# A change to a kernel

A Trainium2 kernel in raw Bass. Each change is traced through the code before it is run; then its result is given, and at the end why.

## The inputs

From the reference program:

~~~python
kernel_name = 'mk_macaron_d1_jaxref_r4_58a9b8'
_drawn_inputs = setup_inputs
def setup_inputs(seed: int=0):
    np.random.seed(seed)
    _w = jnp.asarray
    def _L0_attn_setup():
        import jax, jax.numpy as jnp
        import numpy as np
        B, S, D, H = (4, 2048, 256, 16)
        DH = D // H
        key = jax.random.key(seed)
        ks = jax.random.split(key, 11)
        sc = 0.02
        return {'x': jax.random.normal(ks[0], (B, S, D), dtype=jnp.float32), 'Wp': jax.random.normal(ks[1], (D, D), dtype=jnp.float32) * sc, 'bp': jnp.zeros((D,), dtype=jnp.float32), 'Wq': jax.random.normal(ks[2], (D, D), dtype=jnp.float32) * sc, 'bq': jnp.zeros((D,), dtype=jnp.float32), 'Wk': jax.random.normal(ks[3], (D, D), dtype=jnp.float32) * sc, 'bk': jnp.zeros((D,), dtype=jnp.float32), 'Wv': jax.random.normal(ks[4], (D, D), dtype=jnp.float32) * sc, 'bv': jnp.zeros((D,), dtype=jnp.float32), 'Wo': jax.random.normal(ks[5], (D, D), dtype=jnp.float32) * sc, 'bo': jnp.zeros((D,), dtype=jnp.float32)}
    _L0_attn_in = _L0_attn_setup()
    def _L0_ffn_setup():
        import jax, jax.numpy as jnp
        import numpy as np
        B, S, D = (4, 512, 256)
        O = 256
        E = 8
        K = 2
        key = jax.random.key(seed)
        k1, k2, k3, k4, k5 = jax.random.split(key, 5)
        scale = 1.0 / np.sqrt(D)
        x = jax.random.normal(k1, (B, S, D), dtype=jnp.float32)
        We = jax.random.uniform(k2, (E, D, O), dtype=jnp.float32, minval=-scale, maxval=scale)
        be = jax.random.uniform(k3, (E, O), dtype=jnp.float32, minval=-scale, maxval=scale)
        Wg = jax.random.uniform(k4, (D, E), dtype=jnp.float32, minval=-scale, maxval=scale)
        bg = jax.random.uniform(k5, (E,), dtype=jnp.float32, minval=-scale, maxval=scale)
        return {'x': x, 'We': We, 'be': be, 'Wg': Wg, 'bg': bg}
    _L0_ffn_in = _L0_ffn_setup()
    _d = {'L0_attn_x': _L0_attn_in['x'], 'L0_attn_Wp': _L0_attn_in['Wp'], 'L0_attn_bp': _L0_attn_in['bp'], 'L0_attn_Wq': _L0_attn_in['Wq'], 'L0_attn_bq': _L0_attn_in['bq'], 'L0_attn_Wk': _L0_attn_in['Wk'], 'L0_attn_bk': _L0_attn_in['bk'], 'L0_attn_Wv': _L0_attn_in['Wv'], 'L0_attn_bv': _L0_attn_in['bv'], 'L0_attn_Wo': _L0_attn_in['Wo'], 'L0_attn_bo': _L0_attn_in['bo'], 'L0_ffn_We': _L0_ffn_in['We'], 'L0_ffn_be': _L0_ffn_in['be'], 'L0_ffn_Wg': _L0_ffn_in['Wg'], 'L0_ffn_bg': _L0_ffn_in['bg']}
    _x0 = _d['L0_attn_x']
    _d['L0_attn_x'] = jax.random.normal(jax.random.fold_in(jax.random.key(seed), 1), (4, 2048, 256), dtype=_x0.dtype)
    del _x0
    return _d
def setup_inputs(seed=0):
    import zlib
    import numpy as np
    out = dict(_drawn_inputs(seed))
    spreads = {'L0_attn_bp': (0.0, 0.381),
     'L0_attn_bq': (0.0, 2.0),
     'L0_attn_bk': (0.0, 2.0),
     'L0_attn_bv': (0.0, 0.1),
     'L0_attn_bo': (0.0, 0.1)}
    factors = {'L0_attn_Wq': 22.068, 'L0_attn_Wk': 8.0}
    for name, (base, spread) in spreads.items():
        noise = np.random.default_rng([zlib.crc32(name.encode()), seed]).standard_normal(out[name].shape)
        drawn = base * np.exp(spread * noise) if base else spread * noise
        out[name] = jnp.asarray(drawn.astype(out[name].dtype))
    for name, factor in factors.items():
        out[name] = (out[name] * factor).astype(out[name].dtype)
    return out
~~~

## The kernel

This version passes the check below. Parts that the changes do not touch are left out, as marked.

~~~python
import concourse.bass as bass
from concourse import mybir
from contextlib import ExitStack
INPUTS = ["L0_attn_x", "L0_attn_Wp", "L0_attn_bp", "L0_attn_Wq", "L0_attn_bq", "L0_attn_Wk", "L0_attn_bk",
          "L0_attn_Wv", "L0_attn_bv", "L0_attn_Wo", "L0_attn_bo", "L0_ffn_We", "L0_ffn_be", "L0_ffn_Wg", "L0_ffn_bg"]
B, S, D, H, E = 4, 2048, 256, 16, 8
DH = D // H
PART = 128
TILES = B * S // PART
ROWS = S // TILES
KB = D // PART
PAIRS = TILES // 2
GROUPS = TILES // 2
BANK = 512
EPS = 1e-5
LOWEST_STEP, LAST_STEP = -1, GROUPS + 3
GATE_OPS = 14
RSTD_OPS = 4
ATTN_OPS = 16
MOVES = 2 * B
RESIDUAL_SUMS = 3
class Step:
    def __init__(self, const, reg=None):
        self.const, self.reg = const, reg
    def __add__(self, k):
        return Step(self.const + k, self.reg)
    def __sub__(self, k):
        return Step(self.const - k, self.reg)
    @property
    def slot(self):
        return self.const % 2
    def within(self, count):
        return self.reg is not None or 0 <= self.const < count
    def times(self, per, plus=0):
        value = per * self.const + plus
        return value if self.reg is None else self.reg * (2 * per) + value
def await_(eng, sem, value):
    if not isinstance(value, int) or value > 0:
        eng.wait_ge(sem, value)
def run_steps(eng, body):
    for s in range(LOWEST_STEP, LAST_STEP + 1):
        body(Step(s))
def build(nc, x, Wp, bp, Wq, bq, Wk, bk, Wv, bv, Wo, bo, We, be, Wg, bg, out):
    f32, f32r, u32 = mybir.dt.float32, mybir.dt.float32r, mybir.dt.uint32
    ACT, ALU, AX = mybir.ActivationFunctionType, mybir.AluOpType, mybir.AxisListType
    FFN1, FFN2 = 0, 1
    NF = 2
    LN1, LN2, LN3 = range(3)
    TA, TB, TO, TD = range(4)
    T_OF_LN = {LN1: TA, LN2: TB, LN3: TD}
    T_OF_FFN = {FFN1: TA, FFN2: TD}
    with ExitStack() as ctx:
        def sb(name, shape, dt=f32):
            return ctx.enter_context(nc.sbuf_tensor(name, shape, dt))
        def pb(name):
            return ctx.enter_context(nc.psum_tensor(name, [PART, BANK], f32))
        def sem(name):
            return ctx.enter_context(nc.semaphore(name))
# ... lines 59 to 123 left out
        mix_bank = [pb(f"mix_bank{b}") for b in range(2)]
        t_bank = {TO: tr_bank[0], TB: tr_bank[0], TA: tr_bank[1], TD: tr_bank[1]}
        flat_bank, logit_bank = tr_bank[1][0:NF * 2 * E, 0:2 * PART], tr_bank[1][:, 2 * PART:4 * PART]
        gateT_bank, proj_bank = tr_bank[0], tr_bank[1]
# ... lines 128 to 142 left out
        hi_done = [sem(f"hi_done{i}") for i in range(4)]
        lo_done = [sem(f"lo_done{i}") for i in range(4)]
        flat_done, flat_copied = sem("flat_done"), sem("flat_copied")
        logits_done, gate_ops, second_done = sem("logits_done"), sem("gate_ops"), sem("second_done")
        gateT_done, gateT_copied = sem("gateT_done"), sem("gateT_copied")
        bias_done = [sem(f"bias_done{f}") for f in range(NF)]
        bias_copied = [sem(f"bias_copied{f}") for f in range(NF)]
# ... lines 150 to 163 left out
        def gates_of(s):
            return slice(0 if (s + 1).within(PAIRS) else 2, 4 if (s - 4).within(GROUPS) else 2)
        def gate_round(f, n):
            return n if f == FFN1 else n + 5
        @block.sync
        def _(sp):
# ... lines 170 to 177 left out
            def body(s):
                if s.reg is None and s.const == 1:
                    for moved, source, done, value, arrived in (
                            (moved_qk[:], qk[:, 0:2], qk_copied, 2, qk_moved),
# ... lines 182 to 190 left out
                if a.within(GROUPS):
                    sp.wait_ge(sum_done[FFN2], a.times(2 * RESIDUAL_SUMS, 2 * RESIDUAL_SUMS))
                    if a.reg is None and a.const == GROUPS - 1:
                        sp.dma_start(out_tiles[:, TILES - 1, :], y[:, a.slot, 0, :]).then_inc(y_stored[a.slot], 16)
                        for b in range(B):
# ... lines 196 to 211 left out
        def _(pool):
# ... lines 213 to 233 left out
            for f in range(NF):
                pool.dma_start(bg_col[2 * E * f:2 * E * f + E, 0:1], bg.rearrange("(e o) -> e o", o=1)).then_inc(small_loaded, 16)
            def rstd_step(ln, n):
                done = rstd_done[ln]
                def after(k):
                    pool.wait_ge(done, n.times(RSTD_OPS, k))
                pool.wait_ge(stat_done[ln], n.times(4, 4))
                await_(pool, normed_done[ln], n.times(2))
                nc.gpsimd.tensor_tensor(var_eps[:, ln], mean_var[:, ln, :, 1], eps[:], ALU.add).then_inc(done, 1)
                nc.gpsimd.tensor_tensor(minus_mean[:, ln], mean_var[:, ln, :, 0], minus_one[:], ALU.mult).then_inc(done, 1)
                after(1)
                nc.gpsimd.tensor_tensor(rstd[:, ln], var_eps[:, ln], minus_half[:], ALU.pow).then_inc(done, 1)
                after(3)
                nc.gpsimd.tensor_tensor(shift[:, ln], minus_mean[:, ln], rstd[:, ln], ALU.mult).then_inc(done, 1)
            def base_step(f, n):
                if f == FFN1:
                    await_x(pool, n)
                else:
                    pool.wait_ge(x2_done, n.times(1, 1))
                pool.wait_ge(bias_copied[f], n.times(1, 1))
                await_(pool, sum_done[f], n.times(2 * RESIDUAL_SUMS))
                nc.gpsimd.tensor_tensor(base[:, f], (x_in if f == FFN1 else x2)[:, n.slot], bias_sum[:, f],
                                        ALU.add).then_inc(base_done[f], 1)
            def sum_step(f, n, t):
                done, first = sum_done[f], n.times(2 * RESIDUAL_SUMS, RESIDUAL_SUMS * t)
                pool.wait_ge(chain_done[f], n.times(8, 4 * t + 4))
                pool.wait_ge(scaled_done[f], n.times(4, 2 * t + 2))
                nc.gpsimd.tensor_tensor(chain_sum[:, f, t], chain_sum[:, f, t], scaled[:, f, t, 1], ALU.add).then_inc(done, 1)
                pool.wait_ge(done, n.times(2 * RESIDUAL_SUMS, RESIDUAL_SUMS * t + 1))
                pool.wait_ge(base_done[f], n.times(1, 1))
                nc.gpsimd.tensor_tensor(pool_sum[:, f, t], chain_sum[:, f, t, 0], base[:, f, t], ALU.add).then_inc(done, 1)
                pool.wait_ge(done, n.times(2 * RESIDUAL_SUMS, RESIDUAL_SUMS * t + 2))
                if f == FFN1:
                    await_(pool, normed_done[LN2], (n - 1).times(2))
                else:
                    await_(pool, y_stored[n.slot], n.times(8, -8 * n.slot))
                nc.gpsimd.tensor_tensor((x1 if f == FFN1 else y)[:, n.slot, t], pool_sum[:, f, t], chain_sum[:, f, t, 1],
                                        ALU.add).then_inc(done, 1)
            def x1_bo_step(n):
                if n.reg is None and n.const == 0:
                    pool.wait_ge(setup_dve, 7)
                await_(pool, x2_done, (n - 1).times(1))
                if n.reg is None and n.const in (2, PAIRS):
                    pool.wait_ge(x1_bo_moved, 16 * MOVES)
                if n.reg is None and n.const == PAIRS:
                    nc.gpsimd.tensor_copy(x1_bo[:, 0:2, :], moved_x1_bo[:]).then_inc(x1_bo_done, 1)
                    return
                pool.wait_ge(sum_done[FFN1], n.times(2 * RESIDUAL_SUMS, 2 * RESIDUAL_SUMS))
                nc.gpsimd.tensor_tensor(x1_bo[:, 2 * n.slot:2 * n.slot + 2, :], x1[:, n.slot],
                                        bo_all[:].unsqueeze(1).to_broadcast([PART, 2, D]), ALU.add).then_inc(x1_bo_done, 1)
            rstd_step(LN1, Step(0))
            def gather_step(n, s):
                if n.const == 2:
                    pool.wait_ge(rows_set, 1)
                await_(pool, base_done[FFN1], (s + 1).times(1, 1))
                for t in range(2):
                    j = 2 * n.const + t
                    nc.gpsimd.indirect_dma_start(
                        out=x_in[:, n.slot, t, :], out_offset=None, in_=x_rows[:, :],
                        in_offset=bass.IndirectOffsetOnAxis(ap=x_row[:, j:j + 1], axis=0)).then_inc(x_gathered[n.slot], 16)
            def fill_body(s):
                if s.const >= 0:
                    sum_step(FFN1, s, 0)
                rstd_step(LN1, s + 2)
                if s.const >= 0:
                    sum_step(FFN1, s, 1)
                    rstd_step(LN2, s)
                base_step(FFN1, s + 1)
                gather_step(s + 3, s)
                if s.const >= 1:
                    x1_bo_step(s - 1)
                if s.const == 3:
                    rstd_step(LN3, s - 3)
            def body(s):
                if s.const < 4:
                    fill_body(s)
                    return
                if s.within(PAIRS):
                    sum_step(FFN1, s, 0)
                    sum_step(FFN1, s, 1)
                    rstd_step(LN2, s)
                if (s - 4).within(GROUPS):
                    base_step(FFN2, s - 4)
                if (s - 3).within(GROUPS):
                    rstd_step(LN3, s - 3)
                if (s - 1).within(PAIRS + 1):
                    x1_bo_step(s - 1)
                if (s + 2).within(PAIRS):
                    rstd_step(LN1, s + 2)
                if (s + 1).within(PAIRS):
                    base_step(FFN1, s + 1)
                if (s - 4).within(GROUPS):
                    sum_step(FFN2, s - 4, 0)
                    sum_step(FFN2, s - 4, 1)
                if (s + 3).within(PAIRS):
                    gather_step(s + 3, s)
            run_steps(pool, body)
        @block.scalar
        def _(act):
# ... lines 333 to 337 left out
            nc.scalar.copy(wo_hi[:], tr_bank[0][:, :].rearrange("p (k n) -> p k n", k=KB)).then_inc(setup_act, 1)
            def hi_step(i, n):
                act.wait_ge(T_done[i], n.times(1, 1))
                if i in (TA, TD):
                    await_(act, bank_full[FFN1 if i == TA else FFN2], (n - 1).times(8))
                elif i == TB:
                    await_(act, v_done, n.times(1))
                else:
                    await_(act, proj_done, n.times(1))
                nc.scalar.copy(halves(i, n)[0][:].rearrange("p t k n -> p (t k n)"), t_bank[i][:, :]).then_inc(hi_done[i], 1)
# ... lines 348 to 351 left out
            def second_step(g, cs):
                act.wait_ge(gate_ops, g.times(GATE_OPS, 4))
                nc.scalar.activation(second[:, cs], margin[:, cs], ACT.Exp).then_inc(second_done, 1)
            def gateT_step(g):
                act.wait_ge(gateT_done, g.times(1, 1))
                await_(act, bias_done[FFN1], min(g.const, PAIRS) if g.reg is None else g.times(1))
                await_(act, bias_done[FFN2], (g - 5).times(1))
                nc.scalar.copy(gateT[:], gateT_bank[:, 0:PART]).then_inc(gateT_copied, 1)
            def normalise_step(ln, n):
                source = {LN1: x_in, LN2: x1, LN3: x2}[ln]
                act.wait_ge(rstd_done[ln], n.times(RSTD_OPS, RSTD_OPS))
                await_(act, T_done[T_OF_LN[ln]], n.times(1))
                for t in range(2):
                    nc.scalar.activation(normed[:, ln, t], source[:, n.slot, t], ACT.Identity,
                                         scale=rstd[:, ln, t:t + 1], bias=shift[:, ln, t:t + 1]).then_inc(normed_done[ln], 1)
            def bias_step(f, n):
                act.wait_ge(bias_done[f], n.times(1, 1))
                await_(act, base_done[f], n.times(1))
                nc.scalar.copy(bias_sum[:, f].rearrange("p t n -> p (t n)"), bias_bank[f][:, :]).then_inc(bias_copied[f], 1)
            def scale_step(f, n, t, parts=(0, 1)):
                act.wait_ge(gate_ops, gate_round(f, n).times(GATE_OPS, 12))
                for half in parts:
                    b = 2 * half
                    if half == 0:
                        await_(act, chain_done[f], (n - 1).times(8, 4 * t + 2))
                    else:
                        await_(act, sum_done[f], (n - 1).times(2 * RESIDUAL_SUMS, RESIDUAL_SUMS * t + 1))
                    act.wait_ge(bank_full[f], n.times(8, 4 * t + b + 1))
                    for j in range(2):
                        e = 2 * b + j
                        last = nc.scalar.activation(scaled[:, f, t, half, j], ffn_bank[b][:, j * D:(j + 1) * D],
                                                    ACT.Copy, scale=gate[:, 2 * f + t, e:e + 1])
                    last.then_inc(scaled_done[f], 1)
            def seed_step(n):
                if n.const == 0:
                    act.wait_ge(bias_set, 1)
                    act.wait_ge(setup_dve, 7)
                readers = [(bias_copied[FFN1], n.const + 2) if (n + 1).within(PAIRS) else (v_copied, n.const),
                           (bias_copied[FFN2], n.const - 3) if (n - 4).within(GROUPS) else (qk_copied, 2 * n.const)]
                for t, (read, value) in enumerate(readers):
                    await_(act, read, value)
                    nc.scalar.copy(mix_bank[t][:, :], bqkv[:, 0:2 * D]).then_inc(qk_seeded, 1)
            def qk_step(n, t):
                await_(act, attn_ops, (n - 2).times(ATTN_OPS, 3))
                if n.reg is None and n.const in (2, PAIRS):
                    act.wait_ge(qk_moved, 16 * MOVES)
                if n.reg is None and n.const == PAIRS:
                    nc.scalar.copy(qk[:, t], moved_qk[:, t]).then_inc(qk_copied, 1)
                    return
                act.wait_ge(qk_done, n.times(2, t + 1))
                nc.scalar.copy(qk[:, 2 * n.slot + t].rearrange("p w n -> p (w n)"), mix_bank[t][:, :]).then_inc(qk_copied, 1)
            def v_step(n):
                await_(act, attn_ops, (n - 2).times(ATTN_OPS, 14))
                if n.reg is None and n.const in (2, PAIRS):
                    act.wait_ge(v_moved, 16 * MOVES)
                if n.reg is None and n.const == PAIRS:
                    nc.scalar.copy(v[:, 0:2, :], moved_v[:]).then_inc(v_copied, 1)
                    return
                act.wait_ge(v_done, n.times(1, 1))
                nc.scalar.copy(v[:, 2 * n.slot:2 * n.slot + 2, :].rearrange("p t n -> p (t n)"),
                               mix_bank[0][:, :]).then_inc(v_copied, 1)
            def exp_step(a):
                act.wait_ge(attn_ops, a.times(ATTN_OPS, 7))
                await_(act, attn_ops, (a - 1).times(ATTN_OPS, 14))
                nc.scalar.activation(prob[:], score[:], ACT.Exp, scale=DH ** -0.5).then_inc(exp_done, 1)
            normalise_step(LN1, Step(0))
            for k in range(KB):
                act.wait_ge(we_loaded[k], 16)
# ... lines 420 to 426 left out
            for k in range(KB):
                nc.scalar.copy(wqkv_hi[:, k, 0:2 * D], ffn_bank[2 * k][:, :])
                nc.scalar.copy(wqkv_hi[:, k, 2 * D:3 * D], ffn_bank[2 * k + 1][:, 0:D]).then_inc(setup_act, 1)
            hi_step(TA, Step(0))
            act.wait_ge(setup_pe, 4)
            nc.scalar.copy(bv_wide[:], tr_bank[0][:, 0:KB * PART].rearrange("p (k n) -> p k n", k=KB)).then_inc(setup_act, 1)
            def body(s):
                ffn1, ffn2 = s.within(PAIRS), (s - 4).within(GROUPS)
                drains = s.reg is None and s.const >= PAIRS - 1
                if s.const < 4:
                    fill_body(s)
                    return
                if s.const == 4:
                    scale_step(FFN1, s, 0, (1,))
                    scale_step(FFN1, s, 1, (0,))
                    hi_step(TA, s + 1)
                    hi_step(TB, s - 1)
                    normalise_step(LN3, s - 4)
                    exp_step(s - 3)
                    scale_step(FFN1, s, 1, (1,))
                    qk_step(s - 1, 0)
                    qk_step(s - 1, 1)
                    hi_step(TD, s - 4)
                    v_step(s - 1)
                elif ffn1:
                    scale_step(FFN1, s, 0)
                    if (s + 1).within(PAIRS):
                        hi_step(TA, s + 1)
                    scale_step(FFN1, s, 1)
                flat_step(s + 1)
                if (s - 3).within(GROUPS):
                    hi_step(TO, s - 3)
                if (s - 1).within(PAIRS + 1) and s.const > 4:
                    qk_step(s - 1, 0)
# ... lines 461 to 465 left out
                if ffn2:
                    bias_step(FFN2, s - 4)
                if (s + 1).within(PAIRS):
                    bias_step(FFN1, s + 1)
                if s.within(PAIRS):
                    normalise_step(LN2, s)
                    seed_step(s)
                if ffn2:
                    scale_step(FFN2, s - 4, 0)
                if (s - 3).within(GROUPS):
                    normalise_step(LN3, s - 3)
                if (s - 3).within(GROUPS) and drains:
                    hi_step(TD, s - 3)
                if (s + 2).within(PAIRS):
                    normalise_step(LN1, s + 2)
                if (s - 2).within(GROUPS):
                    exp_step(s - 2)
                if ffn2:
                    scale_step(FFN2, s - 4, 1)
                if (s - 3).within(GROUPS) and not drains:
                    hi_step(TD, s - 3)
                if ffn1:
                    hi_step(TB, s)
            def fill_body(s):
                if s.const >= 0:
                    scale_step(FFN1, s, 0, (1,))
                    hi_step(TA, s + 1)
                if s.const >= 1:
                    hi_step(TB, s - 1)
                if s.const == 3:
                    exp_step(s - 3)
                if s.const >= 0:
                    scale_step(FFN1, s, 1)
                flat_step(s + 1)
                if s.const >= 1:
                    qk_step(s - 1, 0)
                second_step(s + 1, gates_of(s))
                normalise_step(LN1, s + 2)
                if s.const >= 1:
                    qk_step(s - 1, 1)
                    v_step(s - 1)
                scale_step(FFN1, s + 1, 0, (0,))
                if s.const == 3:
                    hi_step(TO, s - 3)
                gateT_step(s + 1)
                if s.const >= 0:
                    normalise_step(LN2, s)
                bias_step(FFN1, s + 1)
                if s.const >= 0:
                    seed_step(s)
            run_steps(act, body)
        @block.vector
        def _(dve):
            def stats_step(ln, n):
                source = {LN1: x_in, LN2: x1, LN3: x2}[ln]
                if ln == LN1:
                    await_x(dve, n)
                for t in range(2):
                    if ln == LN2:
                        dve.wait_ge(sum_done[FFN1], n.times(2 * RESIDUAL_SUMS, RESIDUAL_SUMS * (t + 1)))
                    elif ln == LN3 and t == 0:
                        dve.wait_ge(x2_done, n.times(1, 1))
                    if t == 0:
                        await_(dve, rstd_done[ln], n.times(RSTD_OPS))
                    nc.vector.bn_stats(stats[:, ln, t], source[:, n.slot, t]).then_inc(stat_done[ln], 1)
                dve.wait_ge(stat_done[ln], n.times(4, 2))
                for t in range(2):
                    nc.vector.bn_aggr(mean_var[:, ln, t], stats[:, ln, t]).then_inc(stat_done[ln], 1)
            def lo_step(i, n):
                dve.wait_ge(hi_done[i], n.times(1, 1))
                hi, lo = halves(i, n)
                nc.vector.tensor_tensor(lo[:].rearrange("p t k n -> p (t k n)"), t_bank[i][:, :],
                                        hi[:].rearrange("p t k n -> p (t k n)").bitcast(f32),
                                        ALU.subtract).then_inc(lo_done[i], 1)
            def gate_step(g, cs, part):
                ops, nf = gate_ops, cs.stop - cs.start
# ... lines 542 to 576 left out
                else:
                    after(11)
                    await_(dve, scaled_done[FFN1], min(4 * g.const, 4 * PAIRS) if g.reg is None else g.times(4))
                    await_(dve, scaled_done[FFN2], (g - 5).times(4))
                    nc.vector.tensor_tensor(gate[:, cs], hot_share[:, cs, 0], hot_share[:, cs, 1], ALU.add).then_inc(ops, 1)
                    after(12)
# ... lines 583 to 586 left out
                    nc.vector.tensor_tensor(gate_parts[:, cs, 1:4:2, :], gate[:, cs].unsqueeze(2).to_broadcast([PART, nf, 2, E]),
                                            gate_parts[:, cs, 0:4:2, :], ALU.subtract).then_inc(ops, 1)
            def chain_step(f, n, t, b):
                done = chain_done[f]
                if b == 1:
                    dve.wait_ge(gate_ops, gate_round(f, n).times(GATE_OPS, 12))
                    dve.wait_ge(scaled_done[f], n.times(4, 2 * t + 1))
                    await_(dve, sum_done[f], (n - 1).times(2 * RESIDUAL_SUMS, RESIDUAL_SUMS * (t + 1)))
                dve.wait_ge(bank_full[f], n.times(8, 4 * t + b + 1))
                for j in range(2):
                    e = 2 * b + j
                    if b == 1:
                        start = scaled[:, f, t, 0, j]
                    else:
                        start = chain_sum[:, f, t, j]
                        dve.wait_ge(done, n.times(8, 4 * t + 1 + j))
                    nc.vector.scalar_tensor_tensor(out=chain_sum[:, f, t, j], in0=ffn_bank[b][:, j * D:(j + 1) * D],
                                                   scalar=gate[:, 2 * f + t, e:e + 1], in1=start,
                                                   op0=ALU.mult, op1=ALU.add).then_inc(done, 1)
# ... lines 606 to 608 left out
            def slots_of(a, first):
                return [(2 * a.slot + first + i) % 4 for i in range(2)]
            def score_step(a):
                ops = attn_ops
                dve.wait_ge(qk_copied, a.times(2, 4))
                q_slots = slots_of(a, 1)
                for m in range(3):
                    k_slots = slots_of(a, m)
                    both = len(runs(q_slots)) == 1 and len(runs(k_slots)) == 1
                    if both:
                        last = nc.vector.tensor_tensor(prod[:, m], qk[:, q_slots[0]:q_slots[0] + 2, 0],
                                                       qk[:, k_slots[0]:k_slots[0] + 2, 1], ALU.mult)
                    else:
                        for t in range(2):
                            last = nc.vector.tensor_tensor(prod[:, m, t], qk[:, q_slots[t], 0], qk[:, k_slots[t], 1], ALU.mult)
                    last.then_inc(ops, 1)
            def score_sum_step(a):
                ops = attn_ops
                dve.wait_ge(ops, a.times(ATTN_OPS, 3))
                nc.vector.tensor_reduce(score[:].rearrange("p m h -> p (m h)"),
                                        prod[:].rearrange("p m t (h d) -> p (m t h) d", d=DH), AX.X, ALU.add).then_inc(ops, 1)
            def weights_step(a, part):
                ops = attn_ops
                def after(k):
                    dve.wait_ge(ops, a.times(ATTN_OPS, k))
                if part == 0:
                    after(4)
                    nc.vector.tensor_reduce(most[:], score[:].rearrange("p m h -> p h m"), AX.X, ALU.max).then_inc(ops, 2)
                    after(6)
                    nc.vector.tensor_tensor(score[:], score[:], most[:].unsqueeze(1).to_broadcast([PART, 3, 2 * H]),
                                            ALU.subtract).then_inc(ops, 1)
                else:
                    dve.wait_ge(exp_done, a.times(1, 1))
                    nc.vector.tensor_reduce(total[:, 0], prob[:].rearrange("p m h -> p h m"), AX.X, ALU.add).then_inc(ops, 2)
                    after(9)
                    nc.vector.reciprocal(total[:, 1], total[:, 0]).then_inc(ops, 1)
                    after(10)
                    nc.vector.tensor_tensor(prob[:], prob[:], total[:, 1].unsqueeze(1).to_broadcast([PART, 3, 2 * H]),
                                            ALU.mult).then_inc(ops, 1)
            def value_step(a):
                ops = attn_ops
                dve.wait_ge(ops, a.times(ATTN_OPS, 11))
                dve.wait_ge(v_copied, a.times(1, 2))
                for m in range(3):
                    for t0, t1, at in runs(slots_of(a, m)):
                        nt = t1 - t0
                        last = nc.vector.tensor_tensor(
                            prod[:, m, t0:t1].rearrange("p t (h d) -> p (t h) d", d=DH),
                            v[:, at].rearrange("p t (h d) -> p (t h) d", d=DH),
                            prob[:, m, t0 * H:t1 * H].unsqueeze(2).to_broadcast([PART, nt * H, DH]), ALU.mult)
                    last.then_inc(ops, 1)
            def value_sum_step(a):
                ops = attn_ops
                dve.wait_ge(ops, a.times(ATTN_OPS, 13))
                nc.vector.tensor_tensor(prod[:, 0], prod[:, 0], prod[:, 1], ALU.add).then_inc(ops, 1)
                dve.wait_ge(ops, a.times(ATTN_OPS, 15))
                await_(dve, T_done[TO], a.times(1))
                nc.vector.tensor_tensor(attn[:], prod[:, 0], prod[:, 2], ALU.add).then_inc(ops, 1)
            def x2_step(a):
                dve.wait_ge(proj_done, a.times(1, 1))
                dve.wait_ge(x1_bo_done, a.times(1, 2))
                await_(dve, base_done[FFN2], (a - 1).times(1))
                for t0, t1, at in runs(slots_of(a, 1)):
                    last = nc.vector.tensor_tensor(x2[:, a.slot, t0:t1].rearrange("p t n -> p (t n)"),
                                                   proj_bank[:, t0 * D:t1 * D],
                                                   x1_bo[:, at].rearrange("p t n -> p (t n)"), ALU.add)
                last.then_inc(x2_done, 1)
# ... lines 676 to 679 left out
            dve.wait_ge(consts_set, 1)
            stats_step(LN1, Step(0))
            dve.wait_ge(bp_loaded, 16 * KB)
            nc.vector.tensor_copy(bp_wide[:], bp_col[:].unsqueeze(2).to_broadcast([PART, KB, PART])).then_inc(setup_dve, 1)
# ... lines 684 to 711 left out
            for t in range(NF * 2):
                nc.vector.tensor_scalar(out=be_raw[:], in0=be_lo[:], scalar1=row_mask[:, 2 * t + 1:2 * t + 2],
                                        scalar2=None, op0=ALU.mult).then_inc(masks_set, 1)
                dve.wait_ge(masks_set, 2 * t + 1)
                nc.vector.scalar_tensor_tensor(out=be_rows[:, t, :], in0=be_hi[:], scalar=row_mask[:, 2 * t:2 * t + 1],
# ... lines 717 to 719 left out
            def body(s):
                ffn1, ffn2 = s.within(PAIRS), (s - 4).within(GROUPS)
                drains = s.reg is None and s.const >= PAIRS - 1
                drained = s.reg is None and s.const >= PAIRS
                if s.const < 4:
                    fill_body(s)
                    return
                if s.const == 4:
                    chain_step(FFN1, s, 0, 3)
                    chain_step(FFN1, s, 1, 1)
                    lo_step(TA, s + 1)
                    lo_step(TB, s - 1)
                    weights_step(s - 3, 1)
                    value_step(s - 3)
                    chain_step(FFN1, s, 1, 3)
                    lo_step(TD, s - 4)
                    value_sum_step(s - 3)
                elif ffn1:
                    weights_step(s - 3, 1)
                    chain_step(FFN1, s, 0, 1)
                    value_step(s - 3)
                    chain_step(FFN1, s, 0, 3)
                    if (s + 1).within(PAIRS):
                        lo_step(TA, s + 1)
                    value_sum_step(s - 3)
                    chain_step(FFN1, s, 1, 1)
                    chain_step(FFN1, s, 1, 3)
                gate_step(s + 1, gates_of(s), 0)
                if (s - 3).within(GROUPS):
                    lo_step(TO, s - 3)
                gate_step(s + 1, gates_of(s), 1)
                gate_step(s + 1, gates_of(s), 2)
                if s.within(PAIRS):
                    stats_step(LN2, s)
                if (s - 3).within(GROUPS):
                    x2_step(s - 3)
                    stats_step(LN3, s - 3)
                if (s + 2).within(PAIRS):
                    stats_step(LN1, s + 2)
                if (s - 2).within(GROUPS):
                    score_step(s - 2)
                if ffn2:
                    chain_step(FFN2, s - 4, 0, 1)
                if (s - 2).within(GROUPS):
                    score_sum_step(s - 2)
                if ffn2:
                    chain_step(FFN2, s - 4, 0, 3)
                if (s - 2).within(GROUPS):
                    weights_step(s - 2, 0)
                if (s - 3).within(GROUPS) and drains:
                    lo_step(TD, s - 3)
                if ffn2:
                    chain_step(FFN2, s - 4, 1, 1)
                if (s - 2).within(GROUPS) and drains:
                    weights_step(s - 2, 1)
                    value_step(s - 2)
                    value_sum_step(s - 2)
                if ffn2:
                    chain_step(FFN2, s - 4, 1, 3)
                if (s - 3).within(GROUPS) and not drains:
                    lo_step(TD, s - 3)
                if ffn1:
                    lo_step(TB, s)
            def fill_body(s):
                if s.const >= 0:
                    chain_step(FFN1, s, 0, 3)
                    lo_step(TA, s + 1)
                if s.const >= 1:
                    lo_step(TB, s - 1)
                if s.const == 3:
                    weights_step(s - 3, 1)
                if s.const >= 0:
                    chain_step(FFN1, s, 1, 1)
                stats_step(LN1, s + 2)
                if s.const == 3:
                    value_step(s - 3)
                if s.const >= 0:
                    chain_step(FFN1, s, 1, 3)
                gate_step(s + 1, gates_of(s), 0)
                if s.const == 3:
                    value_sum_step(s - 3)
                gate_step(s + 1, gates_of(s), 1)
                gate_step(s + 1, gates_of(s), 2)
                if s.const == 3:
                    lo_step(TO, s - 3)
                if s.const >= 0:
                    stats_step(LN2, s)
                chain_step(FFN1, s + 1, 0, 1)
                if s.const == 3:
                    x2_step(s - 3)
                    stats_step(LN3, s - 3)
                if s.const >= 2:
                    score_step(s - 2)
                    score_sum_step(s - 2)
                    weights_step(s - 2, 0)
            run_steps(dve, body)
        @block.tensor
        def _(pe):
            pe.wait_ge(ident_set, 2)
            pe.wait_ge(w_loaded, 16 * 4)
            for w in range(3):
                for ob in range(KB):
                    for mb in range(KB):
                        bank = ffn_bank[2 * mb + (w == 2)]
                        at = (w % 2) * D + ob * PART
                        nc.tensor.transpose(bank[:, at:at + PART], w_raw[:, w, ob, mb * PART:(mb + 1) * PART], ident[:])
            for ob in range(KB):
                for mb in range(KB):
# ... lines 828 to 838 left out
            def product(dest, i, n, t, w_hi_, w_lo_, c0, c1, first=True):
                hi, lo = halves(i, n)
                for k in range(KB):
                    nc.tensor.matmul(dest, hi[:, t, k, :], w_hi_[:, k, c0:c1], start=(first and k == 0), stop=False, skip_group_check=not first)
                    nc.tensor.matmul(dest, hi[:, t, k, :], w_lo_[:, k, c0:c1], start=False, stop=False, skip_group_check=not first)
                    last = nc.tensor.matmul(dest, lo[:, t, k, :], w_hi_[:, k, c0:c1], start=False, stop=(k == KB - 1), skip_group_check=not first)
                return last
            def after_pair(n, per=1):
                return per * PAIRS if n.reg is None and n.const >= PAIRS else n.times(per, per)
            def after_group(a, per=1):
                return per * GROUPS if a.reg is None and a.const >= GROUPS else a.times(per, per)
            def T_step(i, n, s):
                source = attn if i == TO else normed[:, {TA: LN1, TB: LN2, TD: LN3}[i]]
                if i == TO:
                    pe.wait_ge(attn_ops, n.times(ATTN_OPS, ATTN_OPS))
                    await_(pe, lo_done[TB], after_pair(s - 1))
                else:
                    pe.wait_ge(normed_done[{TA: LN1, TB: LN2, TD: LN3}[i]], n.times(2, 2))
                    if i == TA and s.const == 4:
                        pe.wait_ge(x2_done, 1)
                    elif i == TA:
                        await_(pe, lo_done[TD], (s - 4).times(1, 1))
                    elif i == TB:
                        pe.wait_ge(gateT_copied, (s + 1).times(1, 1))
                    else:
                        pe.wait_ge(x2_done, (s - 3).times(1, 1))
                for t in range(2):
                    for k in range(KB):
                        at = (t * KB + k) * PART
                        last = nc.tensor.transpose(t_bank[i][:, at:at + PART], source[:, t, k * PART:(k + 1) * PART], ident[:])
                last.then_inc(T_done[i], 1)
            def logits_step(s):
                cs = gates_of(s)
                layers = range(cs.start // 2, cs.stop // 2)
                for f in layers:
                    i = T_OF_FFN[f]
                    n = s + 1 if i == TA else s - 4
                    pe.wait_ge(lo_done[i], n.times(1, 1))
                    for j, (T, k) in enumerate((T, k) for T in halves(i, n) for k in range(KB)):
                        last = nc.tensor.matmul(flat_bank, wg[:, f, k].rearrange("p g w e -> p (g w e)").bitcast(f32r), T[:, :, k, :],
                                                start=(f == layers[0] and j == 0), stop=(f == layers[-1] and j == 3))
                last.then_inc(flat_done, 1)
            def logitsT_step(s):
                pe.wait_ge(flat_copied, (s + 1).times(1, 1))
                for t in range(2):
                    last = nc.tensor.transpose(logit_bank[:, t * NF * 2 * E:(t + 1) * NF * 2 * E],
                                               flat_logits[:, t * PART:(t + 1) * PART], ident[0:NF * 2 * E, 0:NF * 2 * E])
                last.then_inc(logits_done, 1)
            def gateT_step(s):
                pe.wait_ge(gate_ops, (s + 1).times(GATE_OPS, GATE_OPS))
                await_(pe, lo_done[TO], after_group(s - 3))
                if s.reg is None:
                    await_(pe, lo_done[TB], after_pair(s - 1))
                nc.tensor.transpose(gateT_bank[:, 0:PART], gate_parts[:].rearrange("p c k e -> p (c k e)"),
                                    ident[:]).then_inc(gateT_done, 1)
            def bias_step(f, s):
                if s.reg is None and s.const == -1:
                    pe.wait_ge(setup_dve, 7)
                    pe.wait_ge(masks_set, 2 * NF * 2)
                pe.wait_ge(gateT_copied, (s + 1).times(1, 1))
                if f == FFN1:
                    await_(pe, v_copied, (s - 1).times(1, 1))
                else:
                    await_(pe, qk_copied, after_pair(s - 1, 2))
                if s.reg is None:
                    await_(pe, bias_copied[f], (s + 1 if f == FFN1 else s - 4).times(1))
                for t in range(2):
                    last = nc.tensor.matmul(bias_bank[f][:, t * D:(t + 1) * D], gateT[:], be_rows[:, 2 * f + t, :],
                                            start=(t == 0), stop=True, skip_group_check=(t == 1))
                last.then_inc(bias_done[f], 1)
            def ffn_step(f, n, s, t, banks=range(4)):
                i = T_OF_FFN[f]
                pe.wait_ge(lo_done[i], n.times(1, 1))
                for b in banks:
                    if t == 1:
                        before = (f, n, 0)
                    elif f == FFN1:
                        before = (FFN2, s - 5, 1) if (s - 5).within(GROUPS) else (FFN1, n - 1, 1)
                    else:
                        before = (FFN1, s, 1) if s.within(PAIRS) else (FFN2, n - 1, 1)
                    g, m, u = before
                    if b % 2:
                        await_(pe, chain_done[g], m.times(8, 4 * u + b + 1))
                    else:
                        await_(pe, scaled_done[g], m.times(4, 2 * u + b // 2 + 1))
                    product(ffn_bank[b][:, :], i, n, t, we_hi, we_lo, b * BANK, (b + 1) * BANK).then_inc(bank_full[f], 1)
            def qk_step(n, s, t):
                if t == 0:
                    pe.wait_ge(lo_done[TB], n.times(1, 1))
                pe.wait_ge(qk_seeded, n.times(2, t + 1))
                product(mix_bank[t][:, :], TB, n, t, wqkv_hi, wqkv_lo, 0, 2 * D, first=False).then_inc(qk_done, 1)
            def v_step(n):
                pe.wait_ge(qk_copied, n.times(2, 1))
                for t in range(2):
                    last = product(v_bank[:, t * D:(t + 1) * D], TB, n, t, wqkv_hi, wqkv_lo, 2 * D, 3 * D, first=(t == 0))
                last.then_inc(v_done, 1)
            def projection_step(a, s):
                pe.wait_ge(lo_done[TO], a.times(1, 1))
                pe.wait_ge(gate_ops, (s + 1).times(GATE_OPS, 2))
                for t in range(2):
                    last = product(proj_bank[:, t * D:(t + 1) * D], TO, a, t, wo_hi, wo_lo, 0, D)
                last.then_inc(proj_done, 1)
            T_step(TA, Step(0), Step(-1))
            pe.wait_ge(setup_dve, 2)
            for bank, c0, c1 in ((mix_bank[0], 0, 2 * D), (mix_bank[1], D, 3 * D)):
# ... lines 944 to 950 left out
                                           bqkv[:, 2 * D + mb * PART:2 * D + (mb + 1) * PART], ident[:])
            last.then_inc(setup_pe, 1)
            pe.wait_ge(setup_act, 9)
            for mb in range(KB):
                last = nc.tensor.matmul(mix_bank[0][:, 0:D], bv_wide[:, mb, :], woT[:, mb, :],
                                        start=(mb == 0), stop=(mb == KB - 1))
            last.then_inc(setup_pe, 1)
            def body(s):
                drains = s.reg is None and s.const >= PAIRS - 1
                drained = s.reg is None and s.const >= PAIRS
                if s.const < 4:
                    fill_body(s)
                    return
                if s.const == 4:
                    ffn_step(FFN1, s, s, 0, range(3, 4))
                    ffn_step(FFN1, s, s, 1, range(0, 2))
                    T_step(TA, s + 1, s)
                    T_step(TB, s - 1, s - 1)
                    ffn_step(FFN1, s, s, 1, range(2, 4))
                    qk_step(s - 1, s, 0)
                    qk_step(s - 1, s, 1)
                    pe.wait_ge(lo_done[TA], s.const + 2)
                    T_step(TD, s - 4, s - 1)
                    v_step(s - 1)
                    pe.wait_ge(lo_done[TD], 1)
                elif s.within(PAIRS):
                    ffn_step(FFN1, s, s, 0)
                    if (s + 1).within(PAIRS):
                        T_step(TA, s + 1, s)
                    ffn_step(FFN1, s, s, 1)
                logits_step(s)
                if drained:
                    ffn_step(FFN2, s - 4, s, 0, range(0, 1))
                    logitsT_step(s)
                    ffn_step(FFN2, s - 4, s, 0, range(1, 2))
                if (s - 1).within(PAIRS) and s.const > 4:
                    qk_step(s - 1, s, 0)
                if s.const == 4:
                    ffn_step(FFN2, s - 4, s, 0, range(0, 1))
                if not drained:
                    logitsT_step(s)
                if (s - 3).within(GROUPS):
                    T_step(TO, s - 3, s)
                if (s - 1).within(PAIRS) and s.const > 4:
                    qk_step(s - 1, s, 1)
                    v_step(s - 1)
                if drained:
                    ffn_step(FFN2, s - 4, s, 0, range(2, 3))
                if (s - 3).within(GROUPS):
                    projection_step(s - 3, s)
                gateT_step(s)
                if (s - 4).within(GROUPS):
                    if not drained and s.const > 4:
                        ffn_step(FFN2, s - 4, s, 0, range(0, 1))
                    bias_step(FFN2, s)
                    if drained:
                        ffn_step(FFN2, s - 4, s, 0, range(3, 4))
                if (s + 1).within(PAIRS):
                    bias_step(FFN1, s)
                if (s - 4).within(GROUPS):
                    if not drained:
                        ffn_step(FFN2, s - 4, s, 0, range(1, 4))
                    ffn_step(FFN2, s - 4, s, 1, range(0, 2 if drained else 1 if drains else 4))
                if (s - 3).within(GROUPS):
                    T_step(TD, s - 3, s)
                if (s - 4).within(GROUPS) and drains:
                    ffn_step(FFN2, s - 4, s, 1, range(2 if drained else 1, 4))
                if s.within(PAIRS):
                    T_step(TB, s, s)
            def fill_body(s):
                if s.const >= 1:
                    ffn_step(FFN1, s, s, 0, range(3, 4))
                if s.const >= 0:
                    ffn_step(FFN1, s, s, 1, range(0, 1))
                    T_step(TA, s + 1, s)
                if s.const >= 1:
                    T_step(TB, s - 1, s - 1)
                if s.const >= 0:
                    ffn_step(FFN1, s, s, 1, range(1, 4))
                logits_step(s)
                if s.const >= 1:
                    qk_step(s - 1, s, 0)
                    logitsT_step(s)
                    qk_step(s - 1, s, 1)
                    v_step(s - 1)
                if s.const == -1:
                    logitsT_step(s)
                ffn_step(FFN1, s + 1, s + 1, 0, range(0, 1))
                if s.const == 0:
                    logitsT_step(s)
                if s.const == 3:
                    T_step(TO, s - 3, s)
                ffn_step(FFN1, s + 1, s + 1, 0, range(1, 2))
                if s.const >= 1:
                    gateT_step(s)
                ffn_step(FFN1, s + 1, s + 1, 0, range(2, 3))
                if s.const < 1:
                    gateT_step(s)
                if s.const == -1:
                    ffn_step(FFN1, s + 1, s + 1, 0, range(3, 4))
                if s.const == 3:
                    projection_step(s - 3, s)
                bias_step(FFN1, s)
            run_steps(pe, body)
def kernel(**inputs):
    import numpy as np
    import concourse.bacc as bacc
    from concourse.bass_utils import run_bass_kernel_spmd
    nc = bacc.Bacc("TRN2", target_bir_lowering=False, num_devices=1)
    arrays, args = {}, []
    for name in INPUTS:
        a = np.ascontiguousarray(inputs[name])
        arrays[f"in_{name}"] = a
        args.append(nc.dram_tensor(f"in_{name}", a.shape, mybir.dt.from_np(a.dtype), kind="ExternalInput").ap())
    out = nc.dram_tensor("out_x", (B, S, D), mybir.dt.float32, kind="ExternalOutput").ap()
    build(nc, *args, out)
    return run_bass_kernel_spmd(nc, [arrays], core_ids=[0]).results[0]["out_x"]
~~~

## The check

Each version is built for the chip and then run in the instruction-level simulator with its race detector on. The run must end, and the outputs must be finite and agree with the reference within bounds. A version can fail by a data race, a semaphore race, a deadlock, NaN or inf, wrong values, a read of memory that it has not written, or a refusal by the build. The simulator fills memory that was never written with NaN and refuses most reads of bytes that still belong to an earlier tile.

## Change 1, to the kernel above

~~~diff
--- before.py
+++ after.py
@@ -294,10 +294,9 @@
             def fill_body(s):
                 if s.const >= 0:
                     sum_step(FFN1, s, 0)
-                rstd_step(LN1, s + 2)
-                if s.const >= 0:
                     sum_step(FFN1, s, 1)
                     rstd_step(LN2, s)
+                rstd_step(LN1, s + 2)
                 base_step(FFN1, s + 1)
                 gather_step(s + 3, s)
                 if s.const >= 1:
@@ -441,6 +440,7 @@
                     scale_step(FFN1, s, 1, (0,))
                     hi_step(TA, s + 1)
                     hi_step(TB, s - 1)
+                    seed_step(s - 1)
                     normalise_step(LN3, s - 4)
                     exp_step(s - 3)
                     scale_step(FFN1, s, 1, (1,))
@@ -492,6 +492,7 @@
                     hi_step(TA, s + 1)
                 if s.const >= 1:
                     hi_step(TB, s - 1)
+                    seed_step(s - 1)
                 if s.const == 3:
                     exp_step(s - 3)
                 if s.const >= 0:
@@ -500,19 +501,17 @@
                 if s.const >= 1:
                     qk_step(s - 1, 0)
                 second_step(s + 1, gates_of(s))
-                normalise_step(LN1, s + 2)
                 if s.const >= 1:
                     qk_step(s - 1, 1)
                     v_step(s - 1)
                 scale_step(FFN1, s + 1, 0, (0,))
-                if s.const == 3:
-                    hi_step(TO, s - 3)
                 gateT_step(s + 1)
                 if s.const >= 0:
                     normalise_step(LN2, s)
                 bias_step(FFN1, s + 1)
-                if s.const >= 0:
-                    seed_step(s)
+                if s.const == 3:
+                    hi_step(TO, s - 3)
+                normalise_step(LN1, s + 2)
             run_steps(act, body)
         @block.vector
         def _(dve):
@@ -790,7 +789,6 @@
                     weights_step(s - 3, 1)
                 if s.const >= 0:
                     chain_step(FFN1, s, 1, 1)
-                stats_step(LN1, s + 2)
                 if s.const == 3:
                     value_step(s - 3)
                 if s.const >= 0:
@@ -800,16 +798,18 @@
                     value_sum_step(s - 3)
                 gate_step(s + 1, gates_of(s), 1)
                 gate_step(s + 1, gates_of(s), 2)
+                if s.const >= 0:
+                    stats_step(LN2, s)
+                stats_step(LN1, s + 2)
+                chain_step(FFN1, s + 1, 0, 1)
                 if s.const == 3:
                     lo_step(TO, s - 3)
-                if s.const >= 0:
-                    stats_step(LN2, s)
-                chain_step(FFN1, s + 1, 0, 1)
+                if s.const >= 2:
+                    score_step(s - 2)
                 if s.const == 3:
                     x2_step(s - 3)
                     stats_step(LN3, s - 3)
                 if s.const >= 2:
-                    score_step(s - 2)
                     score_sum_step(s - 2)
                     weights_step(s - 2, 0)
             run_steps(dve, body)
@@ -852,6 +852,8 @@
                 if i == TO:
                     pe.wait_ge(attn_ops, n.times(ATTN_OPS, ATTN_OPS))
                     await_(pe, lo_done[TB], after_pair(s - 1))
+                    if s.const == 3:
+                        pe.wait_ge(gateT_copied, s.const + 2)
                 else:
                     pe.wait_ge(normed_done[{TA: LN1, TB: LN2, TD: LN3}[i]], n.times(2, 2))
                     if i == TA and s.const == 4:
@@ -886,9 +888,9 @@
                 last.then_inc(logits_done, 1)
             def gateT_step(s):
                 pe.wait_ge(gate_ops, (s + 1).times(GATE_OPS, GATE_OPS))
-                await_(pe, lo_done[TO], after_group(s - 3))
-                if s.reg is None:
-                    await_(pe, lo_done[TB], after_pair(s - 1))
+                if s.const > 3:
+                    pe.wait_ge(lo_done[TO], after_group(s - 3))
+                await_(pe, lo_done[TB], after_pair(s - 1))
                 nc.tensor.transpose(gateT_bank[:, 0:PART], gate_parts[:].rearrange("p c k e -> p (c k e)"),
                                     ident[:]).then_inc(gateT_done, 1)
             def bias_step(f, s):
@@ -963,6 +965,7 @@
                     return
                 if s.const == 4:
                     ffn_step(FFN1, s, s, 0, range(3, 4))
+                    projection_step(s - 4, s - 1)
                     ffn_step(FFN1, s, s, 1, range(0, 2))
                     T_step(TA, s + 1, s)
                     T_step(TB, s - 1, s - 1)
@@ -994,6 +997,8 @@
                 if (s - 1).within(PAIRS) and s.const > 4:
                     qk_step(s - 1, s, 1)
                     v_step(s - 1)
+                if s.const == 4:
+                    ffn_step(FFN2, s - 4, s, 0, range(1, 2))
                 if drained:
                     ffn_step(FFN2, s - 4, s, 0, range(2, 3))
                 if (s - 3).within(GROUPS):
@@ -1009,7 +1014,7 @@
                     bias_step(FFN1, s)
                 if (s - 4).within(GROUPS):
                     if not drained:
-                        ffn_step(FFN2, s - 4, s, 0, range(1, 4))
+                        ffn_step(FFN2, s - 4, s, 0, range(1 if s.const > 4 else 2, 4))
                     ffn_step(FFN2, s - 4, s, 1, range(0, 2 if drained else 1 if drains else 4))
                 if (s - 3).within(GROUPS):
                     T_step(TD, s - 3, s)
@@ -1038,8 +1043,6 @@
                 ffn_step(FFN1, s + 1, s + 1, 0, range(0, 1))
                 if s.const == 0:
                     logitsT_step(s)
-                if s.const == 3:
-                    T_step(TO, s - 3, s)
                 ffn_step(FFN1, s + 1, s + 1, 0, range(1, 2))
                 if s.const >= 1:
                     gateT_step(s)
@@ -1049,7 +1052,7 @@
                 if s.const == -1:
                     ffn_step(FFN1, s + 1, s + 1, 0, range(3, 4))
                 if s.const == 3:
-                    projection_step(s - 3, s)
+                    T_step(TO, s - 3, s)
                 bias_step(FFN1, s)
             run_steps(pe, body)
 def kernel(**inputs):
~~~

### Trace

1. The diff, hunk by hunk.
- Pool `fill_body`: `rstd_step(LN1, s + 2)` moves behind `sum_step(FFN1, s, 1)` and `rstd_step(LN2, s)` (rstd_done, stat_done, normed_done).
- ACT s=4 and `fill_body`: `seed_step(s - 1)` after `hi_step(TB, s - 1)`, in place of `seed_step(s)` at the body's end (mix_bank 0/1, qk_seeded).
- ACT `fill_body`: `normalise_step(LN1, s + 2)` and `hi_step(TO, 0)` move to the end.
- DVE `fill_body`: `stats_step(LN1, s + 2)` moves behind `stats_step(LN2, s)`; `lo_step(TO)` follows the chain step; `score_step(s - 2)` precedes `x2_step(0)`.
- PE `T_step`: TO at s=3 also waits gateT_copied >= 5. PE `gateT_step`: the lo_done[TO] wait only for s > 3; the lo_done[TB] wait unconditional.
- PE s=4: `projection_step(0, 3)` enters after FFN1 bank 3; FFN2 t=0 bank 1 is issued before the projection of group 1, and the later range starts at 2.
- PE `fill_body` s=3: `T_step(TO, 0, 3)` moves behind gateT; the projection leaves.

2. Seed counts. Old: seeds 0..3 in bodies 0..3, seed 4 in body 4. New: seed 0 in body 1, 1 in 2, 2 in 3, 3 in the s=4 block, then `seed_step(s)` with s=4 later in that body. Each n is seeded once and in order, so qk_seeded reaches 2n+2. Seed 3 waits bias_copied[FFN1] >= 5 (ACT body 3) and qk_copied >= 6 (body 3). Can PE hold anything in mix_bank[0] then? `bias_step(FFN1, 3)` on PE is the last write, and bias_copied 5 follows it. The next PE write there is `qk_step(3, 4, 0)`, behind `qk_seeded, n.times(2, t + 1)` = 7. For mix_bank[1], FFN2's first bias waits qk_copied 8. Closed. For seed 0 the values are bias_copied 2 and nothing for t=1; the PE qk 0 wait is qk_seeded 1. Its ACT predecessors in body 1 are `scale_step(0+1,0,(1,))`, hi TA 2 and hi TB 0, none of which needs qk 0.

3. Do the has_written bits still let the seed accumulate? `product(..., first=False)` uses start=False. The Trainium skill's PSUM page says ACT writes leave bits alone and a matmul without the clear flag adds where bits are set. Only the time of the ACT write changes; no PE write to either mix bank falls between the old and new seed places, so the bits are the same.

4. tr_bank[0] at s=3. New PE order: gateT 3, then TO 0. gateT 3 waits gate_ops 70 and lo_done[TB] >= after_pair(2) = 3, which covers T_step(TB, 2). TO no longer sits in the bank, so dropping its wait is consistent. TO then overwrites what ACT reads in `nc.scalar.copy(gateT[:], gateT_bank...)`: the added `pe.wait_ge(gateT_copied, s.const + 2)` = 5 is ACT's `gateT_step(4)`, the fifth increment. Next write is T_step(TB, 3, 3) at s=4, after projection 0, whose `pe.wait_ge(lo_done[TO], 1)` covers both the hi and lo reads. At s=4 gateT waits lo_done[TO] >= 2 and lo_done[TB] >= 4, as before. At s=-1, after_pair(-2) gives -1 and `await_` skips it.

5. tr_bank[1]. Projection 0 now writes at s=4 after FFN1 bank 3. Earlier readers: flat copy (waited by logitsT 3) and gate reads of logit_bank; `gate_ops` >= 4*14+2 = 58 and gateT 3 already waited 70. The next writer, T_step(TA, 5, 4), waits x2_done >= 1, which is the DVE read of proj_bank. TD follows lo_done[TA] >= 6. No overlap.

6. Does moving the projection past the body boundary deadlock? DVE body 3: chain(4,0,1), lo TO 0, score 1, x2 0 (waits proj_done 1). PE needs for the projection: FFN1 4 bank 3, with lo_done[TA] 5 and chain_done 8*3+4+4 = 32 from chain(3,1,3), earlier in DVE body 3; and lo TO 0, ahead of x2. lo TO needs hi TO on ACT, which is behind `bias_step(FFN1, 4)`: bias_done 5 comes from PE body 3, after TO's transposes, with v_copied 3 already made. ACT's normalise LN2 3 before it needs rstd LN2 3 on Pool, fed by DVE stats LN2 3, which stands before lo TO. No cycle.

7. Pool body 3: `x1_bo_step(2)` waits x2_done >= 1. Items before it: sums, rstd LN2 3, rstd LN1 5, base 4, gather 6. Does anything up to x2 0 need a Pool item behind x1_bo 2? x2 0 needs x1_bo_done 2, from Pool body 2. The only later item is rstd LN3 0, needed by ACT normalise LN3 0 in body 4. ACT before that needs bank_full 37, T_done[TA] 6 and T_done[TB] 4; PE gives the two T_done values after x2_done 1 and normed_done[LN1] 12, the latter from the end of ACT body 3. Closed.

8. Pool's rstd LN1 move. rstd LN1 s+2 waits stats LN1 s+2, which DVE issues after stats LN2 s; stats LN2 s needs sum_done[FFN1] 6s+6, now ahead of it on Pool. The new Pool and DVE orders match. rstd LN1 5 also waits normed_done[LN1] 10, ACT body 2's end. base 4 needs bias_copied 5, which ACT issues before normalise LN1 5. For s=-1: gates 0, stats LN1 1, chain(0,0,1); Pool rstd LN1 1 then base 0, no loop.

9. x_in reuse with the later normalise. Gather 5 in Pool body 2 overwrites slot 1, read by normalise LN1 3 at the end of ACT body 1. `base_done[FFN1]` 4 follows bias_copied 4, made in ACT body 2, later in a strict FIFO. Gather 7 likewise: base_done 6 follows bias_copied 6 in ACT body 4, after normalise LN1 5. The inside of `await_x` is left out, but stats LN1 s+2 reads data gathered in body s-1, before anything in question. normed[LN1] is guarded by T_done[TA] s+2, issued in PE body s.

10. DVE score 1 before x2 0. It overwrites prod, last read by value_sum 0. lo_step(TO, 0) stands before it, and hi_done[TO] follows T_done[TO], which followed attn_ops >= 16; the reads have finished. It increments attn_ops to 19, and qk_copied >= 6 is in ACT body 3 before hi TO. For s=2, score 0 needs qk_copied 4, made in body 2; position is effectively the same. score_sum 1 waits 19. Only DVE increments attn_ops, and TO 0's wait at 16 is already passed.

11. PE s=4, FFN2 bank 1. `before` = (FFN1, 4, 1), so chain_done[FFN1] >= 32+4+1+1 = 38, made by chain(4,1,1) early in DVE body 4. lo_done[TD] 1 is already waited. bank_full[FFN2] order stays b = 0,1,2,3, each once: range(0,1), range(1,2), range(2,4). T_step(TO,1,4) in front needs attn_ops 32, from value_sum 1 in DVE's s=4 block, with exp 1 behind normalise LN3 0, settled in step 7. FFN1 t=1 banks 0,1 after the projection wait scaled_done 17 and chain_done 34, both made in body 3.

12. Halves of TO: hi TO 1 waits proj_done 1, so the later projection 0 has finished reading. The body of `halves` is not printed; each index has its own release wait (bank_full, v_done, proj_done). gate_step's hidden lines are unchanged, and its visible wait scaled_done[FFN1] 4g is met by earlier ACT scales.

13. No fault was found. The riskiest new access is the projection of group 0 into tr_bank[1] across the body boundary, closed by `pe.wait_ge(x2_done, 1)` before TA 5 and by gate_ops 70 before it; next is TO over gateT_bank, closed by gateT_copied 5. The forecast is a pass, with residual doubt over the left-out lines.

Verdict before the run: it passes the check (chance of passing: 88 in 100).

### Result

The version passed the check.

## Why change 1 passed

A near version deadlocked:

~~~text
DeadlockException: Deadlock detected!
simulate(): machine quiescent with 12 timeline(s) still parked — deadlock:
  Core 0: ACT waits for PE, PE waits for DVE, DVE waits for ACT.
  Core 0: ACT is stuck at I-2904 (EventSemaphore, just before kernel.py:358): gateT_done (Sem150) is 4 and must be >= 5. PE I-10793 (Matmult, kernel.py:892) would add 1, but comes 1 instruction after I-10792, where PE is stuck; 32 more instructions would add to it.
  Core 0: PE is stuck at I-10792 (EventSemaphore, just before kernel.py:892): lo_done2 (Sem143) is 0 and must be >= 1. DVE I-6034 (TensorTensor, kernel.py:536) would add 1, but DVE is stuck at it; 31 more instructions would add to it.
[cut]
~~~

From that version to this one:

~~~diff
--- before.py
+++ after.py
@@ -853,4 +853,6 @@
                     pe.wait_ge(attn_ops, n.times(ATTN_OPS, ATTN_OPS))
                     await_(pe, lo_done[TB], after_pair(s - 1))
+                    if s.const == 3:
+                        pe.wait_ge(gateT_copied, s.const + 2)
                 else:
                     pe.wait_ge(normed_done[{TA: LN1, TB: LN2, TD: LN3}[i]], n.times(2, 2))
@@ -887,7 +889,7 @@
             def gateT_step(s):
                 pe.wait_ge(gate_ops, (s + 1).times(GATE_OPS, GATE_OPS))
-                await_(pe, lo_done[TO], after_group(s - 3))
-                if s.reg is None:
-                    await_(pe, lo_done[TB], after_pair(s - 1))
+                if s.const > 3:
+                    pe.wait_ge(lo_done[TO], after_group(s - 3))
+                await_(pe, lo_done[TB], after_pair(s - 1))
                 nc.tensor.transpose(gateT_bank[:, 0:PART], gate_parts[:].rearrange("p c k e -> p (c k e)"),
                                     ident[:]).then_inc(gateT_done, 1)
~~~

The riskiest place is `tr_bank[0]` at s=3, shared by `gateT_bank` and the TO transposes. In the kernel before the change, PE issued `T_step(TO, s - 3, s)` ahead of `gateT_step(s)`, and ACT's `hi_step(TO, s - 3)` stood ahead of `gateT_step(s + 1)`. A gateT wait on `lo_done[TO]` could then be met.

Both orders are now reversed. The near version kept `await_(pe, lo_done[TO], after_group(s - 3))`, which is 1 at s=3. The message shows the cycle: PE waits for lo_done2 >= 1 before the gateT transpose, DVE's lo step waits for ACT, and ACT waits for gateT_done >= 5. The DVE item is the subtract of `lo_step`, whose printed wait is `hi_done[TO]`. ACT's `hi_step(TO, 0)` lies behind its gateT copy, and PE's TO transposes lie behind gateT.

`if s.const > 3:` drops the impossible wait. In the new order TO is the later writer, so the protection moves there: `pe.wait_ge(gateT_copied, s.const + 2)` is 5 at s=3, the fifth gateT copy, so TO cannot overwrite what ACT reads. From s=4 the `lo_done[TO]` wait returns, with value 2. The rule comes from the code and the message: a wait must be met by work that does not stand behind it. The new wait without the relaxed one was not run.

On a chip. No chip run of this version is shown, and a pass in the simulator leaves that open.

The trace in hindsight. The forecast was right. Step 4 decided it: gateT 3 before TO 0, so the `lo_done[TO]` wait is not needed at s=3, and gateT_copied >= 5 guards the overwrite. Step 6 walked the ACT, PE and DVE order and found no cycle. Neither step said that the old wait would deadlock in the new order, which the near version shows. The recounted values (70, 58, 32, 38, 19, 17, 34, 37) all hold. Step 12 rested partly on the left-out `halves` and `gate_step` lines, and step 9 set aside `await_x`; the pass settles those doubts for the simulator only.

To carry over. When two writers of one shared PSUM bank swap places on the PE queue, move the release wait to the new later writer, and check that any wait left on the new earlier writer is not met only by work queued behind it on PE or ACT.
